# Start-up schedule of the DLRM tower: deeper raw-kernel staging, earlier query groups, and the query turn on the tensor engine

A Trainium2 kernel in raw Bass, reviewed for correctness before it was run.

## The reference

~~~python
import numpy as np
import jax
import jax.numpy as jnp
def _softmax(x, axis=-1):
    return jax.nn.softmax(x, axis=axis)
def _gelu(x):
    return jax.nn.gelu(x, approximate=True)
def _silu(x):
    return jax.nn.silu(x)
def _sigmoid(x):
    return jax.nn.sigmoid(x)
def _layernorm(x, axis=-1, eps=1e-05):
    m = jnp.mean(x, axis=axis, keepdims=True)
    v = jnp.var(x, axis=axis, keepdims=True)
    return (x - m) / jnp.sqrt(v + eps)
def _scatter_add(tgt, idx, src, axis=0):
    return tgt.at[idx].add(src)
def _segment_sum(src, seg, n):
    return jax.ops.segment_sum(src, seg, n)
kernel_name = 'mk_dlrm_tower_d1_rec_r8_258692'
def setup_inputs(seed: int=0):
    np.random.seed(seed)
    _w = jnp.asarray
    def _rec_inputs():
        import jax
        import jax.numpy as jnp
        _tk = jax.random.key(seed)
        dense_ctx = jax.random.normal(jax.random.fold_in(_tk, 190), (512, 16), jnp.float32)
        ids = jnp.stack([jax.random.randint(jax.random.fold_in(_tk, 200 + f), (512,), 0, v, jnp.int32) for f, v in enumerate([1000, 1000, 1250, 1250, 12500, 1250, 12500, 125000, 125000, 1250, 1250, 12500, 12500, 1250, 125000, 12500, 1000, 1000, 1000, 12500, 1000, 1250, 1000, 1250, 12500, 12500, 1000, 1250, 1000, 1000, 1000, 1000])], axis=1)
        tbl_0 = 0.05 * jax.random.normal(jax.random.fold_in(_tk, 500 + 0), (1000, 64), jnp.float32)
        tbl_1 = 0.05 * jax.random.normal(jax.random.fold_in(_tk, 500 + 1), (1000, 64), jnp.float32)
        tbl_2 = 0.05 * jax.random.normal(jax.random.fold_in(_tk, 500 + 2), (1250, 64), jnp.float32)
        tbl_3 = 0.05 * jax.random.normal(jax.random.fold_in(_tk, 500 + 3), (1250, 64), jnp.float32)
        tbl_4 = 0.05 * jax.random.normal(jax.random.fold_in(_tk, 500 + 4), (12500, 64), jnp.float32)
        tbl_5 = 0.05 * jax.random.normal(jax.random.fold_in(_tk, 500 + 5), (1250, 64), jnp.float32)
        tbl_6 = 0.05 * jax.random.normal(jax.random.fold_in(_tk, 500 + 6), (12500, 64), jnp.float32)
        tbl_7 = 0.05 * jax.random.normal(jax.random.fold_in(_tk, 500 + 7), (125000, 64), jnp.float32)
        tbl_8 = 0.05 * jax.random.normal(jax.random.fold_in(_tk, 500 + 8), (125000, 64), jnp.float32)
        tbl_9 = 0.05 * jax.random.normal(jax.random.fold_in(_tk, 500 + 9), (1250, 64), jnp.float32)
        tbl_10 = 0.05 * jax.random.normal(jax.random.fold_in(_tk, 500 + 10), (1250, 64), jnp.float32)
        tbl_11 = 0.05 * jax.random.normal(jax.random.fold_in(_tk, 500 + 11), (12500, 64), jnp.float32)
        tbl_12 = 0.05 * jax.random.normal(jax.random.fold_in(_tk, 500 + 12), (12500, 64), jnp.float32)
        tbl_13 = 0.05 * jax.random.normal(jax.random.fold_in(_tk, 500 + 13), (1250, 64), jnp.float32)
        tbl_14 = 0.05 * jax.random.normal(jax.random.fold_in(_tk, 500 + 14), (125000, 64), jnp.float32)
        tbl_15 = 0.05 * jax.random.normal(jax.random.fold_in(_tk, 500 + 15), (12500, 64), jnp.float32)
        tbl_16 = 0.05 * jax.random.normal(jax.random.fold_in(_tk, 500 + 16), (1000, 64), jnp.float32)
        tbl_17 = 0.05 * jax.random.normal(jax.random.fold_in(_tk, 500 + 17), (1000, 64), jnp.float32)
        tbl_18 = 0.05 * jax.random.normal(jax.random.fold_in(_tk, 500 + 18), (1000, 64), jnp.float32)
        tbl_19 = 0.05 * jax.random.normal(jax.random.fold_in(_tk, 500 + 19), (12500, 64), jnp.float32)
        tbl_20 = 0.05 * jax.random.normal(jax.random.fold_in(_tk, 500 + 20), (1000, 64), jnp.float32)
        tbl_21 = 0.05 * jax.random.normal(jax.random.fold_in(_tk, 500 + 21), (1250, 64), jnp.float32)
        tbl_22 = 0.05 * jax.random.normal(jax.random.fold_in(_tk, 500 + 22), (1000, 64), jnp.float32)
        tbl_23 = 0.05 * jax.random.normal(jax.random.fold_in(_tk, 500 + 23), (1250, 64), jnp.float32)
        tbl_24 = 0.05 * jax.random.normal(jax.random.fold_in(_tk, 500 + 24), (12500, 64), jnp.float32)
        tbl_25 = 0.05 * jax.random.normal(jax.random.fold_in(_tk, 500 + 25), (12500, 64), jnp.float32)
        tbl_26 = 0.05 * jax.random.normal(jax.random.fold_in(_tk, 500 + 26), (1000, 64), jnp.float32)
        tbl_27 = 0.05 * jax.random.normal(jax.random.fold_in(_tk, 500 + 27), (1250, 64), jnp.float32)
        tbl_28 = 0.05 * jax.random.normal(jax.random.fold_in(_tk, 500 + 28), (1000, 64), jnp.float32)
        tbl_29 = 0.05 * jax.random.normal(jax.random.fold_in(_tk, 500 + 29), (1000, 64), jnp.float32)
        tbl_30 = 0.05 * jax.random.normal(jax.random.fold_in(_tk, 500 + 30), (1000, 64), jnp.float32)
        tbl_31 = 0.05 * jax.random.normal(jax.random.fold_in(_tk, 500 + 31), (1000, 64), jnp.float32)
        _rk = jax.random.fold_in(_tk, 7)
        W_top1 = 0.0441942 * jax.random.normal(jax.random.fold_in(_tk, 801), (512, 512), jnp.float32)
        W_top2 = 0.0441942 * jax.random.normal(jax.random.fold_in(_tk, 802), (512, 256), jnp.float32)
        W_top3 = 0.0625 * jax.random.normal(jax.random.fold_in(_tk, 803), (256, 1), jnp.float32)
        b_top1 = jnp.zeros((512,), jnp.float32)
        b_top2 = jnp.zeros((256,), jnp.float32)
        return (dense_ctx, ids, tbl_0, tbl_1, tbl_2, tbl_3, tbl_4, tbl_5, tbl_6, tbl_7, tbl_8, tbl_9, tbl_10, tbl_11, tbl_12, tbl_13, tbl_14, tbl_15, tbl_16, tbl_17, tbl_18, tbl_19, tbl_20, tbl_21, tbl_22, tbl_23, tbl_24, tbl_25, tbl_26, tbl_27, tbl_28, tbl_29, tbl_30, tbl_31, W_top1, b_top1, W_top2, b_top2, W_top3)
    dense_ctx, ids, tbl_0, tbl_1, tbl_2, tbl_3, tbl_4, tbl_5, tbl_6, tbl_7, tbl_8, tbl_9, tbl_10, tbl_11, tbl_12, tbl_13, tbl_14, tbl_15, tbl_16, tbl_17, tbl_18, tbl_19, tbl_20, tbl_21, tbl_22, tbl_23, tbl_24, tbl_25, tbl_26, tbl_27, tbl_28, tbl_29, tbl_30, tbl_31, W_top1, b_top1, W_top2, b_top2, W_top3 = _rec_inputs()
    def _L0_rec_setup():
        import jax, jax.numpy as jnp
        import numpy as np
        B = 256
        NUM_FIELDS = 32
        EMBED = 64
        P = NUM_FIELDS * (NUM_FIELDS - 1) // 2
        _ROW, _COL = np.triu_indices(NUM_FIELDS, k=1)
        ROW_IDX = jnp.asarray(_ROW, dtype=jnp.int32)
        COL_IDX = jnp.asarray(_COL, dtype=jnp.int32)
        key = jax.random.key(seed)
        k1, k2 = jax.random.split(key)
        emb_inputs = jax.random.normal(k1, (B, NUM_FIELDS, EMBED), dtype=jnp.float32)
        fan_in = P * EMBED
        fan_out = EMBED
        std = float(np.sqrt(2.0 / (fan_in + fan_out)))
        kernel = jax.random.normal(k2, (EMBED, P, EMBED), dtype=jnp.float32) * std
        return {'emb_inputs': emb_inputs, 'kernel': kernel}
    _L0_rec_all = _L0_rec_setup()
    _L0_rec_in = {k: v for k, v in _L0_rec_all.items() if k in ('kernel',)}
    del _L0_rec_all
    return {'dense_ctx': dense_ctx, 'ids': ids, 'tbl_0': tbl_0, 'tbl_1': tbl_1, 'tbl_2': tbl_2, 'tbl_3': tbl_3, 'tbl_4': tbl_4, 'tbl_5': tbl_5, 'tbl_6': tbl_6, 'tbl_7': tbl_7, 'tbl_8': tbl_8, 'tbl_9': tbl_9, 'tbl_10': tbl_10, 'tbl_11': tbl_11, 'tbl_12': tbl_12, 'tbl_13': tbl_13, 'tbl_14': tbl_14, 'tbl_15': tbl_15, 'tbl_16': tbl_16, 'tbl_17': tbl_17, 'tbl_18': tbl_18, 'tbl_19': tbl_19, 'tbl_20': tbl_20, 'tbl_21': tbl_21, 'tbl_22': tbl_22, 'tbl_23': tbl_23, 'tbl_24': tbl_24, 'tbl_25': tbl_25, 'tbl_26': tbl_26, 'tbl_27': tbl_27, 'tbl_28': tbl_28, 'tbl_29': tbl_29, 'tbl_30': tbl_30, 'tbl_31': tbl_31, 'W_top1': W_top1, 'b_top1': b_top1, 'W_top2': W_top2, 'b_top2': b_top2, 'W_top3': W_top3, 'L0_rec_kernel': _L0_rec_in['kernel']}
def reference(dense_ctx, ids, tbl_0, tbl_1, tbl_2, tbl_3, tbl_4, tbl_5, tbl_6, tbl_7, tbl_8, tbl_9, tbl_10, tbl_11, tbl_12, tbl_13, tbl_14, tbl_15, tbl_16, tbl_17, tbl_18, tbl_19, tbl_20, tbl_21, tbl_22, tbl_23, tbl_24, tbl_25, tbl_26, tbl_27, tbl_28, tbl_29, tbl_30, tbl_31, W_top1, b_top1, W_top2, b_top2, W_top3, L0_rec_kernel):
    import jax
    import jax.numpy as jnp
    def _L0_rec_ref(emb_inputs, kernel):
        import jax, jax.numpy as jnp
        import numpy as np
        B = 256
        NUM_FIELDS = 32
        EMBED = 64
        P = NUM_FIELDS * (NUM_FIELDS - 1) // 2
        _ROW, _COL = np.triu_indices(NUM_FIELDS, k=1)
        ROW_IDX = jnp.asarray(_ROW, dtype=jnp.int32)
        COL_IDX = jnp.asarray(_COL, dtype=jnp.int32)
        p = emb_inputs[:, ROW_IDX]
        q = emb_inputs[:, COL_IDX]
        return jnp.einsum('bne,hne,bnh->bn', p, kernel, q)
    e = jnp.stack([tbl_0[ids[:, 0]], tbl_1[ids[:, 1]], tbl_2[ids[:, 2]], tbl_3[ids[:, 3]], tbl_4[ids[:, 4]], tbl_5[ids[:, 5]], tbl_6[ids[:, 6]], tbl_7[ids[:, 7]], tbl_8[ids[:, 8]], tbl_9[ids[:, 9]], tbl_10[ids[:, 10]], tbl_11[ids[:, 11]], tbl_12[ids[:, 12]], tbl_13[ids[:, 13]], tbl_14[ids[:, 14]], tbl_15[ids[:, 15]], tbl_16[ids[:, 16]], tbl_17[ids[:, 17]], tbl_18[ids[:, 18]], tbl_19[ids[:, 19]], tbl_20[ids[:, 20]], tbl_21[ids[:, 21]], tbl_22[ids[:, 22]], tbl_23[ids[:, 23]], tbl_24[ids[:, 24]], tbl_25[ids[:, 25]], tbl_26[ids[:, 26]], tbl_27[ids[:, 27]], tbl_28[ids[:, 28]], tbl_29[ids[:, 29]], tbl_30[ids[:, 30]], tbl_31[ids[:, 31]]], axis=1)
    z = _L0_rec_ref(e, L0_rec_kernel)
    z = z.reshape(z.shape[0], -1)
    h = jnp.concatenate([z, dense_ctx], axis=1)
    h = jnp.maximum(h @ W_top1 + b_top1, 0.0)
    h = jnp.maximum(h @ W_top2 + b_top2, 0.0)
    y = h @ W_top3
    return y
_drawn_inputs = setup_inputs
def setup_inputs(seed=0):
    import zlib
    import numpy as np
    out = dict(_drawn_inputs(seed))
    spreads = {'b_top1': (0.0, 0.1), 'b_top2': (0.0, 0.1)}
    factors = {'tbl_0': 8.0,
     'tbl_1': 8.0,
     'tbl_2': 8.0,
     'tbl_3': 8.0,
     'tbl_4': 8.0,
     'tbl_5': 8.0,
     'tbl_6': 8.0,
     'tbl_7': 8.0,
     'tbl_8': 8.0,
     'tbl_9': 8.0,
     'tbl_10': 8.0,
     'tbl_11': 8.0,
     'tbl_12': 8.0,
     'tbl_13': 8.0,
     'tbl_14': 8.0,
     'tbl_15': 8.0,
     'tbl_16': 8.0,
     'tbl_17': 8.0,
     'tbl_18': 8.0,
     'tbl_19': 8.0,
     'tbl_20': 8.0,
     'tbl_21': 8.0,
     'tbl_22': 8.0,
     'tbl_23': 8.0,
     'tbl_24': 8.0,
     'tbl_25': 8.0,
     'tbl_26': 8.0,
     'tbl_27': 8.0,
     'tbl_28': 8.0,
     'tbl_29': 8.0,
     'tbl_30': 8.0,
     'tbl_31': 8.0,
     'L0_rec_kernel': 8.0}
    for name, (base, spread) in spreads.items():
        noise = np.random.default_rng([zlib.crc32(name.encode()), seed]).standard_normal(out[name].shape)
        drawn = base * np.exp(spread * noise) if base else spread * noise
        out[name] = jnp.asarray(drawn.astype(out[name].dtype))
    for name, factor in factors.items():
        out[name] = (out[name] * factor).astype(out[name].dtype)
    return out
~~~

## The kernel before

This version passed the check below.

~~~python
from contextlib import ExitStack
import concourse.bass as bass
from concourse import mybir
FP32 = mybir.dt.float32
FP32R = mybir.dt.float32r
INT32 = mybir.dt.int32
ALU = mybir.AluOpType
ACT = mybir.ActivationFunctionType
AX_X = mybir.AxisListType.X
P = 128
FIELDS = 32
EMB = 64
NPAIR = FIELDS * (FIELDS - 1) // 2
GROUP = 4
NGROUP = FIELDS // GROUP
KCOLS = NPAIR * EMB
KCHUNK = 16
CW = KCOLS // KCHUNK
HW = CW // 2
BANK = 512
PIECE = 2 * BANK
SLOTS = 3
PRODS = 6
RAWS = 3
QS = 4
PART = 8
SCALAR_SHARE = [0.25, 0.36, 0.36, 0.36]
V_WEIGHT = [3.0, 3.0, 3.0, 3.0]
FIRST_GROUP = 12.0
GROUP_PERIOD = 4.2
HI_COST = 1.84
LO_COST = 2.2
SUM_COST = 0.5
T_APART = 3
def pair_column(i, j):
    return j * (j - 1) // 2 + i
def plan_pieces():
    edges = [0, 6] + list(range(16, NPAIR + 1, 16))
    columns = [(i, j) for j in range(FIELDS) for i in range(j)]
    pieces = []
    for lo, hi in zip(edges, edges[1:]):
        runs = []
        for i, j in columns[lo:hi]:
            if runs and runs[-1][0] == j:
                runs[-1][2] = i + 1
            else:
                runs.append([j, i, i + 1])
        pieces.append(runs)
    return pieces
def plan_reductions(pieces, tile, tiles, busy):
    last = tile == tiles - 1
    clock, tensor, pool, taken = 0.0, 0.0, 0.0, -9
    kinds, shares = [], []
    for k, piece in enumerate(pieces):
        w = sum(i1 - i0 for _, i0, i1 in piece)
        a = round(w * SCALAR_SHARE[tile])
        n = w - a
        clock += 0.0667 * w + 0.068 * len(piece) + (0.0 if tile else 0.6)
        tensor = max(tensor, clock - 2.0) + 0.055 * w + (0.25 if tile or last else 0.1)
        pool = max(pool, clock - 1.0) + (0.0 if last else 0.79)
        cost_t, cost_g = 0.11 * n + 0.2, 0.125 * n + 0.5
        options = [(0.068 + 0.0667 * n + V_WEIGHT[tile], "V")]
        if n >= 6 and k not in busy and k - taken >= T_APART:
            options.append((max(tensor, clock) + cost_t - clock, "T"))
        if n >= 6 and not (last and k >= len(pieces) - 4):
            options.append((max(pool, clock) + cost_g - clock, "G"))
        kind = "V" if last and k >= len(pieces) - 2 else min(options)[1]
        if kind == "V":
            clock += 0.068 + 0.0667 * n
        elif kind == "T":
            tensor, taken = max(tensor, clock) + cost_t, k
            clock += 0.068 + 0.0083 * n
        else:
            pool = max(pool, clock) + cost_g
            clock += 0.068 + 0.0083 * n
        kinds.append(kind)
        shares.append(a)
    return kinds, shares
def plan_start(pieces):
    order = {e: [] for e in ("sync", "tensor", "scalar", "vector")}
    turn = [FIRST_GROUP + GROUP_PERIOD * g for g in range(NGROUP)]
    low, mult, split = [], [], []
    clock = scalar = 0.0
    while len(mult) < len(pieces):
        c, g, k = len(split), len(low), len(mult)
        ready = []
        if g < NGROUP:
            ready.append((turn[g] + 1.4, 0, "group"))
        group = pieces[k][-1][0] // GROUP
        chunk = (pair_column(pieces[k][-1][2] - 1, pieces[k][-1][0]) * EMB) // CW
        if group < g and chunk < c:
            start = max(low[group], split[chunk], mult[k - SLOTS] if k >= SLOTS else 0.0) + 0.1
            ready.append((start + 0.9, 1, "piece"))
        if c < KCHUNK:
            load = 2.5 if c < RAWS else split[c - RAWS] + 0.1
            arrive = max(load + 2.2, 4.6 + 1.5 * c)
            ready.append((max(arrive, scalar) + HI_COST, 2, "chunk"))
        now = [r for r in ready if r[0] <= clock]
        at, _, what = min(now, key=lambda r: r[1]) if now else min(ready)
        clock = max(clock, at)
        if what == "group":
            order["sync"].append((turn[g] - 2.5, "group", g))
            order["tensor"].append((turn[g], "group", g))
            order["scalar"].append((turn[g] + 0.9, "group", g))
            clock += 0.6
            low.append(clock)
        elif what == "piece":
            order["tensor"].append((start, "piece", k))
            clock += 0.0667 * sum(i1 - i0 for _, i0, i1 in pieces[k]) + 0.07 * len(pieces[k])
            order["scalar"].append((clock, "piece", k))
            mult.append(clock)
            clock += SUM_COST
        else:
            order["sync"].append((load, "chunk", c))
            scalar = max(arrive, scalar) + HI_COST
            order["scalar"].append((scalar - HI_COST, "chunk", c))
            clock += LO_COST
            split.append(clock)
        order["vector"].append((at, what, {"group": g, "piece": k, "chunk": c}[what]))
    assert len(split) == KCHUNK and len(low) == NGROUP
    return {e: [(what, n) for _, what, n in sorted(o, key=lambda x: x[0])] for e, o in order.items()}
def dlrm_tower(nc, dense, ids, tables, k_raw, w1, b1, w2, b2, w3, ident_in, y_out):
    TILES = ids.shape[1]
    D1 = w1.shape[2]
    D2 = w2.shape[2]
    A1, A2 = w1.shape[1], w2.shape[1]
    M1, M2 = D1 // P, D2 // P
    NDENSE = dense.shape[2]
    TOWER = 4
    TOWER_AT = [4, 9, 14, 19]
    T_LAG = 3
    Q_LAG = 1
    G_LAG = 4
    F_LAG = 3
    NOT_T = [at - T_LAG - d for at in TOWER_AT for d in range(T_APART)]
    pieces = plan_pieces()
    NP = len(pieces)
    plans = [plan_reductions(pieces, t, TILES, NOT_T if t else []) for t in range(TILES)]
    kinds = [plan[0] for plan in plans]
    shares = [plan[1] for plan in plans]
    width = [sum(i1 - i0 for _, i0, i1 in piece) for piece in pieces]
    col0 = [pair_column(piece[0][1], piece[0][0]) for piece in pieces]
    last_piece = [max(k for k in range(NP) if pieces[k][0][0] // GROUP <= g) for g in range(NGROUP)]
    chunk_of = [-(-(col0[k] + width[k]) * EMB // CW) - 1 for k in range(NP)]
    def count(kind, t, k):
        n = sum(kinds[s].count(kind) for s in range(t))
        return n + kinds[t][:k + 1].count(kind)
    assert all(a > 0 for share in shares for a in share)
    rest = [[w - a for w, a in zip(width, share)] for share in shares]
    with ExitStack() as ctx:
        def sb(name, shape, dt=FP32):
            return ctx.enter_context(nc.sbuf_tensor(name, shape, dt))
        def psum(name, shape):
            return ctx.enter_context(nc.psum_tensor(name, shape, FP32))
        def sem(name):
            return ctx.enter_context(nc.semaphore(name))
        ksplit = sb("ksplit", [P, KCOLS], FP32R)
        early = sb("early", [P, max(RAWS * HW, A1 * D1 + A2 * D2)])
        kraw = early[:, 0:RAWS * HW].rearrange("p (s n) -> p s n", s=RAWS)
        w1_sb = early[:, 0:A1 * D1].rearrange("p (a m) -> p a m", a=A1)
        w2_sb = early[:, A1 * D1:A1 * D1 + A2 * D2].rearrange("p (a m) -> p a m", a=A2)
        ids_sb = sb("ids_sb", [P, TILES, FIELDS], INT32)
        emb = sb("emb", [P, 2, FIELDS, EMB])
        qhi = sb("qhi", [P, QS, GROUP * P], FP32R)
        qlo = sb("qlo", [P, QS, GROUP * P], FP32R)
        prod = sb("prod", [P, PRODS, PIECE])
        z = sb("z", [P, 2, D1])
        ident = sb("ident", [P, P])
        w3_sb = sb("w3_sb", [P, M2])
        b1_sb = sb("b1_sb", [P, M1])
        b2_sb = sb("b2_sb", [P, M2])
        act_t = sb("act_t", [P, D1])
        h1_t = sb("h1_t", [P, D1])
        y_sb = sb("y_sb", [1, 2, P])
        ps_t = psum("ps_t", [P, SLOTS, PIECE])
        ps_q = psum("ps_q", [P, GROUP * P])
        ps_m = psum("ps_m", [P, BANK])
        ids_in = sem("ids_in")
        ident_sem = sem("ident_sem")
        weights_in = sem("weights_in")
        dense_in = [sem(f"dense_in{b}") for b in range(2)]
        raw_in = [sem(f"raw_in{s}") for s in range(RAWS)]
        emb_in = [[sem(f"emb_in{b}_{g}") for g in range(NGROUP)] for b in range(2)]
        khi_done = sem("khi_done")
        klo_done = sem("klo_done")
        turned = sem("turned")
        qhi_done = sem("qhi_done")
        qlo_done = sem("qlo_done")
        pairs_done = sem("pairs_done")
        mult_done = sem("mult_done")
        vsum_done = sem("vsum_done")
        asum_done = sem("asum_done")
        tsum_done = sem("tsum_done")
        gsum_step = sem("gsum_step")
        tfinal_done = sem("tfinal_done")
        gfinal_done = sem("gfinal_done")
        tower_mm = sem("tower_mm")
        tower_act = sem("tower_act")
        y_stored = [sem(f"y_stored{b}") for b in range(2)]
        def side_steps(t, k):
            steps = []
            if t < TILES and k - T_LAG >= 0 and kinds[t][k - T_LAG] == "T":
                steps.append(("T", t, k - T_LAG))
            if t > 0 and k < T_LAG and kinds[t - 1][NP + k - T_LAG] == "T":
                steps.append(("T", t - 1, NP + k - T_LAG))
            if t > 0 and k in TOWER_AT:
                steps.append(("M", t - 1, TOWER_AT.index(k)))
            return steps
        users = [u for t in range(TILES + 1) for k in range(NP if t < TILES else TOWER_AT[-1] + 1)
                 for u in side_steps(t, k)]
        assert len(set(users)) == len(users)
        def wait_ps_m_free(pe, user):
            n = users.index(user)
            if n == 0:
                return
            kind, t, k = users[n - 1]
            if kind == "T":
                pe.wait_ge(tfinal_done, count("T", t, k))
            else:
                pe.wait_ge(tower_act, t * TOWER + k + 1)
        start = plan_start(pieces)
        def wait_emb(eng, t, g):
            eng.wait_ge(emb_in[t % 2][g], 16 * GROUP * (t // 2 + 1))
        TURN_AT, LOW_AT = [{} for _ in range(TILES)], [{} for _ in range(TILES)]
        for t in range(TILES):
            if t > 0:
                for g, k in {3: 0, 4: 4, 5: 8, 6: 12, 7: 17}.items():
                    TURN_AT[t][k] = LOW_AT[t][k + Q_LAG] = t * NGROUP + g
            if t + 1 < TILES:
                for g, k in {0: 22, 1: 25, 2: 28}.items():
                    TURN_AT[t][k] = LOW_AT[t][k + Q_LAG] = (t + 1) * NGROUP + g
        HALVINGS = (EMB // PART).bit_length() - 1
        block = ctx.enter_context(nc.Block())
        @block.sync
        def _(sp):
            def load_chunk(c):
                if c >= RAWS:
                    sp.wait_ge(klo_done, c - RAWS + 1)
                sp.dma_start(kraw[:, c % RAWS, :], k_raw[c]).then_inc(raw_in[c % RAWS], 16)
            sp.dma_start(ids_sb[:], ids).then_inc(ids_in, 16)
            sp.dma_start(ident[:], ident_in).then_inc(ident_sem, 16)
            for c in range(KCHUNK):
                load_chunk(c)
            sp.wait_ge(klo_done, KCHUNK)
            sp.dma_start(w1_sb, w1).then_inc(weights_in, 16)
            sp.dma_start(w2_sb, w2).then_inc(weights_in, 16)
        @block.gpsimd
        def _(pool):
            steps = [0]
            def gather(t, f):
                if t >= 2 and f == 0:
                    pool.wait_ge(mult_done, (t - 1) * NP)
                pool.indirect_dma_start(
                    emb[:, t % 2, f, :], None, tables[f],
                    bass.IndirectOffsetOnAxis(ap=ids_sb[:, t, f:f + 1], axis=0),
                ).then_inc(emb_in[t % 2][f // GROUP], 16)
            def halve(t, k):
                pool.wait_ge(mult_done, t * NP + k + 1)
                v = prod[:, (t * NP + k) % PRODS, 0:rest[t][k] * EMB].rearrange("p (n e) -> p n e", e=EMB)
                w = EMB // 2
                while w >= PART:
                    if w < EMB // 2:
                        pool.wait_ge(gsum_step, steps[0])
                    pool.tensor_tensor(v[:, :, 0:w], v[:, :, 0:w], v[:, :, w:2 * w], ALU.add).then_inc(gsum_step, 1)
                    steps[0] += 1
                    w //= 2
            pool.wait_ge(ids_in, 16)
            for f in range(FIELDS):
                gather(0, f)
            for t in range(TILES):
                for k in range(NP):
                    if kinds[t][k] == "G":
                        halve(t, k)
                    if t + 1 < TILES:
                        for f in range(k * FIELDS // NP, (k + 1) * FIELDS // NP):
                            gather(t + 1, f)
        @block.scalar
        def _(act):
            def split_chunk(c):
                act.wait_ge(raw_in[c % RAWS], 16 * (c // RAWS + 1))
                for half in range(2):
                    o = c * CW + half * HW
                    rows = slice(half * 64, half * 64 + 64)
                    last = act.activation(ksplit[rows, o:o + HW], kraw[rows, c % RAWS, :], ACT.Copy)
                last.then_inc(khi_done, 1)
            def high_q(n):
                t, g = divmod(n, NGROUP)
                act.wait_ge(turned, n + 1)
                if n >= QS:
                    s, h = divmod(n - QS, NGROUP)
                    act.wait_ge(pairs_done, s * NP + last_piece[h] + 1)
                act.activation(qhi[:, n % QS], ps_q[:], ACT.Copy).then_inc(qhi_done, 1)
            def load_dense(t):
                if t >= 2:
                    act.wait_ge(tower_mm, (t - 2) * TOWER + 1)
                act.dma_start(z[:, t % 2, NPAIR:NPAIR + NDENSE], dense[:, t]).then_inc(dense_in[t % 2], 16)
            def tower(t, step):
                act.wait_ge(tower_mm, t * TOWER + step + 1)
                if step == 0:
                    last = act.activation(act_t[:], ps_m[:], ACT.Copy)
                elif step == 1:
                    act.wait_ge(weights_in, 80)
                    for m in range(M1):
                        last = act.activation(h1_t[:, m * P:(m + 1) * P], ps_m[:, m * P:(m + 1) * P],
                                              ACT.Relu, bias=b1_sb[:, m:m + 1])
                elif step == 2:
                    for m in range(M2):
                        last = act.activation(act_t[:, m * P:(m + 1) * P], ps_m[:, m * P:(m + 1) * P],
                                              ACT.Relu, bias=b2_sb[:, m:m + 1])
                else:
                    if t >= 2:
                        act.wait_ge(y_stored[t % 2], 16 * (t // 2))
                    last = act.activation(y_sb[:, t % 2, :], ps_m[0:1, 0:P], ACT.Copy)
                last.then_inc(tower_act, 1)
                if step == 0 and t + 2 < TILES:
                    load_dense(t + 2)
                if step == TOWER - 1:
                    act.wait_ge(tower_act, (t + 1) * TOWER)
                    act.dma_start(y_out[:, t * P:(t + 1) * P], y_sb[:, t % 2, :]).then_inc(y_stored[t % 2], 16)
            def sum_share(t, k):
                act.wait_ge(mult_done, t * NP + k + 1)
                for c in range(rest[t][k], width[k]):
                    src = prod[:, (t * NP + k) % PRODS, c * EMB:(c + 1) * EMB]
                    last = act.activation(src, src, ACT.Copy, accum_out=z[:, t % 2, col0[k] + c:col0[k] + c + 1])
                last.then_inc(asum_done, 1)
            def piece(t, k):
                if t > 0 and k + 1 in TOWER_AT:
                    tower(t - 1, TOWER_AT.index(k + 1))
                if k in TURN_AT[t]:
                    high_q(TURN_AT[t][k])
                sum_share(t, k)
            for what, n in start["scalar"]:
                if what == "chunk":
                    split_chunk(n)
                elif what == "group":
                    high_q(n)
                else:
                    piece(0, n)
            act.dma_start(w3_sb[:], w3).then_inc(weights_in, 16)
            act.dma_start(b1_sb[:], b1).then_inc(weights_in, 16)
            act.dma_start(b2_sb[:], b2).then_inc(weights_in, 16)
            load_dense(0)
            load_dense(1)
            for t in range(1, TILES):
                for k in range(NP):
                    piece(t, k)
            for step in range(TOWER):
                tower(TILES - 1, step)
            act.wait_ge(y_stored[0], 16 * ((TILES + 1) // 2))
            act.wait_ge(y_stored[1], 16 * (TILES // 2))
        @block.vector
        def _(dve):
            def split_chunk(c):
                dve.wait_ge(khi_done, c + 1)
                for half in range(2):
                    o = c * CW + half * HW
                    rows = slice(half * 64, half * 64 + 64)
                    other = slice(64 - half * 64, 128 - half * 64)
                    last = dve.tensor_tensor(ksplit[other, o:o + HW], kraw[rows, c % RAWS, :],
                                             ksplit[rows, o:o + HW], ALU.subtract)
                last.then_inc(klo_done, 1)
            def low_q(n):
                dve.wait_ge(qhi_done, n + 1)
                dve.tensor_tensor(qlo[:, n % QS], ps_q[:], qhi[:, n % QS], ALU.subtract).then_inc(qlo_done, 1)
            def multiply(t, k):
                n = t * NP + k
                if t >= 2 and k == 0:
                    dve.wait_ge(tower_mm, (t - 2) * TOWER + 1)
                if n >= PRODS:
                    s, h = divmod(n - PRODS, NP)
                    done = {"V": vsum_done, "T": tsum_done, "G": gfinal_done}[kinds[s][h]]
                    dve.wait_ge(done, count(kinds[s][h], s, h))
                    dve.wait_ge(asum_done, n - PRODS + 1)
                dve.wait_ge(pairs_done, n + 1)
                o = 0
                for j, i0, i1 in pieces[k]:
                    w = (i1 - i0) * EMB
                    last = dve.tensor_tensor(
                        prod[:, n % PRODS, o:o + w], ps_t[:, n % SLOTS, o:o + w],
                        emb[:, t % 2, i0:i1, :].rearrange("p i e -> p (i e)"), ALU.mult)
                    o += w
                last.then_inc(mult_done, 1)
            def sum_piece(t, k):
                dve.wait_ge(mult_done, t * NP + k + 1)
                src = prod[:, (t * NP + k) % PRODS, 0:rest[t][k] * EMB].rearrange("p (n e) -> p n e", e=EMB)
                dve.tensor_reduce(z[:, t % 2, col0[k]:col0[k] + rest[t][k]], src, AX_X, ALU.add).then_inc(vsum_done, 1)
            def finish_sum(t, k):
                dve.wait_ge(tsum_done, count("T", t, k))
                src = ps_m[:, 0:rest[t][k] * PART].rearrange("p (n r) -> p n r", r=PART)
                dve.tensor_reduce(z[:, t % 2, col0[k]:col0[k] + rest[t][k]], src, AX_X, ALU.add).then_inc(tfinal_done, 1)
            def finish_halved(t, k):
                dve.wait_ge(gsum_step, HALVINGS * count("G", t, k))
                src = prod[:, (t * NP + k) % PRODS, 0:rest[t][k] * EMB].rearrange("p (n e) -> p n e", e=EMB)
                dve.tensor_reduce(z[:, t % 2, col0[k]:col0[k] + rest[t][k]], src[:, :, 0:PART],
                                  AX_X, ALU.add).then_inc(gfinal_done, 1)
            def piece(t, k):
                multiply(t, k)
                if k in LOW_AT[t]:
                    low_q(LOW_AT[t][k])
                for lag, kind, do in ((1, "V", sum_piece), (F_LAG, "T", finish_sum), (G_LAG, "G", finish_halved)):
                    s, h = divmod(t * NP + k - lag, NP)
                    if s >= 0 and kinds[s][h] == kind:
                        do(s, h)
            for what, n in start["vector"]:
                if what == "chunk":
                    split_chunk(n)
                elif what == "group":
                    low_q(n)
                else:
                    piece(0, n)
            for t in range(1, TILES):
                for k in range(NP):
                    piece(t, k)
            t = TILES - 1
            for lag, kind, do in ((G_LAG, "G", finish_halved), (F_LAG, "T", finish_sum), (1, "V", sum_piece)):
                for h in range(NP - lag, NP):
                    if kinds[t][h] == kind:
                        do(t, h)
        @block.tensor
        def _(pe):
            def turn(n):
                t, g = divmod(n, NGROUP)
                wait_emb(pe, t, g)
                if n >= 1:
                    pe.wait_ge(qlo_done, n)
                for f in range(GROUP):
                    for half in range(2):
                        last = pe.matmul(ps_q[half * EMB:(half + 1) * EMB, f * P:(f + 1) * P],
                                         emb[:, t % 2, GROUP * g + f, :], ident[:], start=True, stop=True)
                last.then_inc(turned, 1)
            def bilinear(t, k):
                n = t * NP + k
                pe.wait_ge(qlo_done, t * NGROUP + pieces[k][-1][0] // GROUP + 1)
                if t == 0:
                    pe.wait_ge(klo_done, chunk_of[k] + 1)
                if n >= SLOTS:
                    pe.wait_ge(mult_done, n - SLOTS + 1)
                o = 0
                for j, i0, i1 in pieces[k]:
                    q = (t * NGROUP + j // GROUP) % QS
                    f = j % GROUP
                    i = i0
                    while i < i1:
                        w = min((i1 - i) * EMB, BANK - o % BANK)
                        src = pair_column(i, j) * EMB
                        dst = ps_t[:, n % SLOTS, o:o + w]
                        pe.matmul(dst, qhi[:, q, f * P:(f + 1) * P], ksplit[:, src:src + w],
                                  start=True, stop=False)
                        last = pe.matmul(dst, qlo[:, q, f * P:(f + 1) * P], ksplit[:, src:src + w],
                                         start=False, stop=True)
                        o += w
                        i += w // EMB
                last.then_inc(pairs_done, 1)
            def sum_piece(t, k):
                wait_ps_m_free(pe, ("T", t, k))
                pe.wait_ge(mult_done, t * NP + k + 1)
                w = rest[t][k]
                src = prod[:, (t * NP + k) % PRODS, 0:w * EMB].rearrange("p (n s r) -> p s n r", n=w, r=PART)
                dst = ps_m[:, 0:w * PART].rearrange("p (n r) -> p n r", r=PART)
                for s in range(EMB // PART):
                    last = pe.matmul(dst, ident[:], src[:, s], start=(s == 0), stop=(s == EMB // PART - 1))
                last.then_inc(tsum_done, 1)
            def tower(t, step):
                wait_ps_m_free(pe, ("M", t, step))
                if step == 0:
                    pe.wait_ge(vsum_done, count("V", t, NP - 1))
                    pe.wait_ge(asum_done, (t + 1) * NP)
                    pe.wait_ge(tfinal_done, count("T", t, NP - 1))
                    pe.wait_ge(gfinal_done, count("G", t, NP - 1))
                    pe.wait_ge(dense_in[t % 2], 16 * (t // 2 + 1))
                    for a in range(A1):
                        last = pe.transpose(ps_m[:, a * P:(a + 1) * P], z[:, t % 2, a * P:(a + 1) * P], ident[:])
                elif step == 1:
                    pe.wait_ge(weights_in, 80)
                    pe.wait_ge(tower_act, t * TOWER + step)
                    for m in range(M1):
                        for a in range(A1):
                            last = pe.matmul(ps_m[:, m * P:(m + 1) * P], w1_sb[:, a, m * P:(m + 1) * P],
                                             act_t[:, a * P:(a + 1) * P], start=(a == 0), stop=(a == A1 - 1))
                elif step == 2:
                    pe.wait_ge(tower_act, t * TOWER + step)
                    for m in range(M2):
                        for a in range(A2):
                            last = pe.matmul(ps_m[:, m * P:(m + 1) * P], w2_sb[:, a, m * P:(m + 1) * P],
                                             h1_t[:, a * P:(a + 1) * P], start=(a == 0), stop=(a == A2 - 1))
                else:
                    pe.wait_ge(tower_act, t * TOWER + step)
                    for a in range(M2):
                        last = pe.matmul(ps_m[0:1, 0:P], w3_sb[:, a:a + 1], act_t[:, a * P:(a + 1) * P],
                                         start=(a == 0), stop=(a == M2 - 1))
                last.then_inc(tower_mm, 1)
            def side(t, k):
                for kind, s, what in side_steps(t, k):
                    (sum_piece if kind == "T" else tower)(s, what)
            def piece(t, k):
                bilinear(t, k)
                if k in TURN_AT[t]:
                    turn(TURN_AT[t][k])
                side(t, k)
            pe.wait_ge(ident_sem, 16)
            for what, n in start["tensor"]:
                if what == "group":
                    turn(n)
                else:
                    piece(0, n)
            for t in range(1, TILES):
                for k in range(NP):
                    piece(t, k)
            for k in range(TOWER_AT[-1] + 1):
                side(TILES, k)
def kernel(dense_ctx, ids, W_top1, b_top1, W_top2, b_top2, W_top3, L0_rec_kernel, **tbls):
    import numpy as np
    import concourse.bacc as bacc
    from concourse.bass_utils import run_bass_kernel_spmd
    batch = ids.shape[0]
    tiles = batch // P
    row, col = np.triu_indices(FIELDS, k=1)
    order = np.lexsort((row, col))
    k = np.asarray(L0_rec_kernel)[:, order, :].reshape(EMB, KCHUNK, 2, HW)
    w1 = np.asarray(W_top1)
    w1 = np.concatenate([w1[:NPAIR][order], w1[NPAIR:]], axis=0)
    w2 = np.asarray(W_top2)
    def by_partition(a):
        return np.ascontiguousarray(a.reshape(-1, P, a.shape[1]).transpose(1, 0, 2))
    ins = {
        "dense": by_partition(np.asarray(dense_ctx)),
        "ids": by_partition(np.asarray(ids)),
        **{f"tbl_{f}": np.ascontiguousarray(tbls[f"tbl_{f}"]) for f in range(FIELDS)},
        "k_raw": np.ascontiguousarray(k.transpose(1, 2, 0, 3).reshape(KCHUNK, P, HW)),
        "w1": by_partition(w1),
        "b1": np.ascontiguousarray(np.asarray(b_top1).reshape(-1, P).T),
        "w2": by_partition(w2),
        "b2": np.ascontiguousarray(np.asarray(b_top2).reshape(-1, P).T),
        "w3": np.ascontiguousarray(np.asarray(W_top3).reshape(-1, P).T),
        "identity": np.eye(P, dtype=np.float32),
    }
    nc = bacc.Bacc("TRN2", target_bir_lowering=False, num_devices=1)
    ap = {n: nc.dram_tensor(n, a.shape, mybir.dt.from_np(a.dtype), kind="ExternalInput").ap() for n, a in ins.items()}
    y = nc.dram_tensor("y", (1, batch), FP32, kind="ExternalOutput").ap()
    dlrm_tower(nc, ap["dense"], ap["ids"], [ap[f"tbl_{f}"] for f in range(FIELDS)], ap["k_raw"], ap["w1"], ap["b1"],
               ap["w2"], ap["b2"], ap["w3"], ap["identity"], y)
    out = run_bass_kernel_spmd(nc, [ins], core_ids=[0])
    return out.results[0]["y"].reshape(batch, 1)
~~~

## The change

The change shortens the start-up phase, in which the interaction kernel is loaded and split into high and low parts while the first tile begins. A fourth raw staging slot lets the chunk loads run further ahead, and planning the first query group at 9.0 instead of 12.0 lets the pairs start sooner. The lower half of each turned query is now produced by a PE transpose instead of a full fp32 matmul with the identity; the upper half keeps the matmul. The unused "sync" list is dropped from the planner.

~~~diff
--- before.py
+++ after.py
@@ -20,14 +20,14 @@
 BANK = 512
 PIECE = 2 * BANK
 SLOTS = 3
 PRODS = 6
-RAWS = 3
+RAWS = 4
 QS = 4
 PART = 8
 SCALAR_SHARE = [0.25, 0.36, 0.36, 0.36]
 V_WEIGHT = [3.0, 3.0, 3.0, 3.0]
-FIRST_GROUP = 12.0
+FIRST_GROUP = 9.0
 GROUP_PERIOD = 4.2
 HI_COST = 1.84
 LO_COST = 2.2
 SUM_COST = 0.5
@@ -76,9 +76,9 @@
         kinds.append(kind)
         shares.append(a)
     return kinds, shares
 def plan_start(pieces):
-    order = {e: [] for e in ("sync", "tensor", "scalar", "vector")}
+    order = {e: [] for e in ("tensor", "scalar", "vector")}
     turn = [FIRST_GROUP + GROUP_PERIOD * g for g in range(NGROUP)]
     low, mult, split = [], [], []
     clock = scalar = 0.0
     while len(mult) < len(pieces):
@@ -98,9 +98,8 @@
         now = [r for r in ready if r[0] <= clock]
         at, _, what = min(now, key=lambda r: r[1]) if now else min(ready)
         clock = max(clock, at)
         if what == "group":
-            order["sync"].append((turn[g] - 2.5, "group", g))
             order["tensor"].append((turn[g], "group", g))
             order["scalar"].append((turn[g] + 0.9, "group", g))
             clock += 0.6
             low.append(clock)
@@ -110,9 +109,8 @@
             order["scalar"].append((clock, "piece", k))
             mult.append(clock)
             clock += SUM_COST
         else:
-            order["sync"].append((load, "chunk", c))
             scalar = max(arrive, scalar) + HI_COST
             order["scalar"].append((scalar - HI_COST, "chunk", c))
             clock += LO_COST
             split.append(clock)
@@ -423,11 +421,11 @@
                 wait_emb(pe, t, g)
                 if n >= 1:
                     pe.wait_ge(qlo_done, n)
                 for f in range(GROUP):
-                    for half in range(2):
-                        last = pe.matmul(ps_q[half * EMB:(half + 1) * EMB, f * P:(f + 1) * P],
-                                         emb[:, t % 2, GROUP * g + f, :], ident[:], start=True, stop=True)
+                    rows = emb[:, t % 2, GROUP * g + f, :]
+                    pe.transpose(ps_q[0:EMB, f * P:(f + 1) * P], rows, ident[:])
+                    last = pe.matmul(ps_q[EMB:P, f * P:(f + 1) * P], rows, ident[:], start=True, stop=True)
                 last.then_inc(turned, 1)
             def bilinear(t, k):
                 n = t * NP + k
                 pe.wait_ge(qlo_done, t * NGROUP + pieces[k][-1][0] // GROUP + 1)
~~~

## The check

The check is the build for the chip, then a run in the instruction-level simulator with its race detector on. The run must end, and the outputs must be finite and agree with the reference within bounds. The ways it can end:

A. it passes
B. a data race: two accesses to the same memory (SBUF, PSUM or DRAM) that nothing orders, a PSUM bank conflict among them
C. a semaphore race: a wait that different increments can meet, or an increment or clear that is not ordered with a wait and can change what the wait sees
D. deadlock or hang: instructions wait on each other for ever, whether the build finds the cycle, the simulator stops, or the run times out
E. NaN or inf turns up in an output or on the way
F. wrong values: finite, but they differ from the reference by more than the check allows
G. a read of memory that was never written or still holds another tile's data, or an access out of bounds
H. the build refuses the kernel: no space, an operand or instruction that the hardware rules do not allow, or a check of the builder such as low-precision accumulation
I. the chip stops the program with an error

## The review, before the run

**Engine orders from `plan_start` (highest risk).** The new constants reorder three in-order queues, so a cycle is the main danger. Working the planner by hand gives these orders (c = chunk, g = group, p = piece):
- Scalar: c0 c1 c2 g0 c3 c4 c5 g1 p0 c6 g2 p1 c7 g3 p2 c8 p3 g4 p4 p5 g5 p6 p7 g6 p8 p9 g7 c9 p10 c10 …
- Vector: c0 c1 c2 g0 c3 p0 c4 g1 c5 p1 c6 g2 p2 p3 p4 c7 g3 p5 c8 p6 g4 p7 p8 g5 p9 g6 g7 p10 p11 p12 c9 …
- Tensor: g0 p0 g1 p1 g2 p2 p3 p4 g3 p5 p6 g4 p7 p8 g5 p9 g6 g7 p10 …

The planner does not model the reuse of `qhi`. `high_q(n)` for n >= 4 waits `pairs_done` for `last_piece`, which is 0, 2, 5, 8 for groups 0 to 3.
- Scalar g4 needs pairs_done 1, g5 needs 3, g6 needs 6 and g7 needs 9.
- Tensor issues p0, p2, p5 and p8 before g4, g5, g6 and g7 respectively. None of these pieces needs anything that scalar places behind the blocked group. For example, p8 needs qlo_done 5, klo_done 5 and mult_done 6, all reached earlier.

Other cross waits also resolve:
- Vector p6 to p9 need asum_done 1 to 4. Scalar p0 to p3 all stand before g4.
- Load c waits klo_done c-3. Scalar c8 needs vector c4, c9 needs c5, c13 needs c9 (after p12) and c15 needs c11 (between p16 and p17). Scalar meets each of these after the matching vector step.
- Vector sorts by ready time, so its order differs from the planner's own trace. Every ready time still lies after the finish of what it depends on, and tied pieces keep their order.
- For T sums, PE at piece k sums piece k-3. The previous T piece is at least three earlier, and its `finish_sum` sits in a vector piece no later than k-3.
- The later hook `TURN_AT[0][22]` needs qlo_done 8. Vector g7 precedes it, and scalar c15 precedes p22.

**Raw ring.** `kraw`, `raw_in` and the wait `sp.wait_ge(klo_done, c - RAWS + 1)` all follow `RAWS`. Slot c%4 is rewritten only after vector finished chunk c-4, and vector had waited `khi_done`. Each `raw_in[s]` has one DMA in flight, so its 16-steps cannot mix.

**`early` shared with W1/W2.** 4*992 = 3968 now exceeds 2048+1024 = 3072, and the `max` covers it. The weights load after `sp.wait_ge(klo_done, KCHUNK)`.

**SBUF space.** Bytes per partition: ksplit 126976, early 15872, ids 512, emb 16384, qhi and qlo 16384, prod 24576, z 4096, ident 512, act_t and h1_t 4096, y_sb 1024, small tiles about 96. The total is about 210528. The Trainium skill's SBUF page leaves roughly 208 KiB (212992) after descriptor scratch, so about 2.4 KB remain. It is tight but fits. PSUM stays exactly full at 16 KiB.

**The turn.** `pe.transpose(ps_q[0:EMB, …], rows, ident[:])` maps [128, 64] to [64, 128], fp32 in and out. The tower already uses an fp32 transpose with the same identity. The matmul writes partitions 64-127, so the two writes fall in different quadrants. Per the Trainium skill's PSUM page, clearing of the written bits is per bank and quadrant and leaves data in place, so neither half damages the other. Nothing accumulates in `ps_q`. The final matmul of the eight instructions carries `turned`, and PE completes in order. Reuse is held by `pe.wait_ge(qlo_done, n)`.

**Numerics.** The transpose moves values exactly. The high/low split and the reductions are unchanged.

**Removed "sync" list.** The sync block loops over chunks directly and never reads `start["sync"]`, so no KeyError arises.

**Initialised reads.** `emb_in` guards both PE instructions, and `ident_sem` is waited once at the start of the tensor block.

Least trust: the regenerated start orders, then the SBUF margin.

A 0.89, B 0.02, C 0.01, D 0.03, E 0.005, F 0.01, G 0.01, H 0.02, I 0.005.

Forecast: A.

## The result

The version passed the check.

## Which parts matter

Each of these was run through the same check:

- the change without its part at lines 24 to 24 (from `RAWS = 3`) of the kernel before: passed the check
- the change without its part at lines 29 to 29 (from `FIRST_GROUP = 12.0`) of the kernel before: passed the check
- the change without its part at lines 427 to 429 (from `for half in range(2):`) of the kernel before: passed the check

## Why

**What the runs decide.** The version passes. It also passes with `RAWS = 3` back, with `FIRST_GROUP = 12.0` back, and with the old pair of matmuls in `turn` back. No single one of these three parts is needed for the pass. Reverting two together, or restoring the "sync" list alone, is not run.

**Raw ring.** Depth enters through `RAWS` everywhere: `kraw`, `raw_in`, `c % RAWS` and `sp.wait_ge(klo_done, c - RAWS + 1)`. With four slots, chunk c waits for `klo_done` at c-3, which means chunk c-4 is split. Vector had itself waited for `khi_done` on that chunk, so scalar's reads are over too. The 16 chunks make four rounds, and `16 * (c // RAWS + 1)` counts them per slot.

**Size.** `kraw` grows from 2976 to 3968 columns, past the 3072 that W1 and W2 need. `max(RAWS * HW, A1 * D1 + A2 * D2)` now takes the other branch. Had `early` been sized by the weights alone, slot 3 would have run past its end. The review's sum of 210528 bytes leaves a little over 2 KB under about 208 KiB. `RAWS = 5` would add 3968 and exceed that figure (not run).

**Weights over the ring.** W1 and W2 overlay the slots. `sp.wait_ge(klo_done, KCHUNK)` holds both loads until every chunk is split.

**Start orders.** `plan_start` fixes the order of three in-order queues; its times serve to order the work, and none of them reaches the kernel. Within each kind the times never decrease, and the sort is stable, so groups, pieces and chunks each keep their own order. What the new constants can change is how the kinds mix.

The planner does not model the reuse of `qhi`. `high_q` for groups 4 to 7 waits for `pairs_done` 1, 3, 6 and 9. In the tensor order of the review, p0, p2, p5 and p8 stand ahead of g4, g5, g6 and g7, and the review finds none of them waiting on scalar work behind the blocked group, so each count can be reached.

A list with `turn(5)` ahead of piece 0 on tensor would hang (not run). `turn(5)` waits for `qlo_done` 5, `low_q(4)` for `qhi_done` 5, and `high_q(4)` for `pairs_done` 1. That increment is in the bilinear of piece 0, behind `turn(5)`.

**The turn.** The transpose fills `ps_q[0:EMB, ...]` and the matmul fills `ps_q[EMB:P, ...]`, with the same `rows` and `ident`. Both halves must hold the same q, because `ksplit` stacks high and low parts of the kernel on the two halves of the partitions. Nothing accumulates in `ps_q`.

`last` is the matmul of the fourth field, the last of eight instructions, and it carries `turned`. On the transpose, the increment could come while that matmul still wrote rows that `high_q` reads. `pe.wait_ge(qlo_done, n)` keeps the next turn off the bank until scalar and vector have read it.

**Removed list.** The kernel reads only `start["scalar"]`, `start["vector"]` and `start["tensor"]`. `load` is still computed where `arrive` needs it.

**Not settled.** No time is shown, so whether the start became shorter is open. No generated order is printed; the one used here is the review's hand trace. The size of the error is not shown either.

## On a chip

The pass does not show whether the planned times match a chip; by the code, chip times that differ from the plan should cost waiting, since the built order is fixed and the engines hand over by semaphore. A poor estimate at build time can still produce an order that hangs. It also does not show on silicon that the fp32 transpose and the fp32 matmul give the same q in both halves of `ps_q`; the Trainium skill's PSUM page says that transposes write the input dtype uncast, which does not settle it. No chip run is shown.

## The review in hindsight

The forecast was right. The step that decided it was the check that the planner leaves out: "The planner does not model the reuse of `qhi`", followed by the counts 1, 3, 6 and 9 against the tensor order. Those counts follow from `last_piece` = 0, 2, 5, 8, and the listed order puts the needed pieces first.

The size of `early` and the sum of SBUF bytes were the other useful steps. They showed that the `max` in `early` changes branch and that about 2.4 KB remain.

One weak spot is that "Vector sorts by ready time" and "tied pieces keep their order" are given as results. The argument behind them is short: no term of `start` falls as k rises, `scalar` only grows, and the sort is stable. Stating it would have shown that each kind keeps its own order; how the kinds mix still needs the trace.

"The transpose moves values exactly" was given without a source, and nothing shown tests it beyond the passes.

## What to carry to other kernels

When a constant deepens a staging ring, check that the slot index, the semaphore list, the reuse wait and the backing allocation all follow it, and sum the memory again. When a planner's constants reorder several in-order queues, list the waits it does not model and check that each increment stands ahead of its waiter's dependants. When one of two writes to a PSUM bank changes instruction, check that the semaphore still sits on the last write and that neither write disturbs an accumulation in that bank.
